# Forward pass of Toeplitz, ConvNeXt and window-attention layers on eight maps

A Trainium2 kernel in Tile, and a series of changes to it. Each change is traced through the code, then its result is given.

Two Toeplitz token-mixing layers run as Python generators that `weave` interleaves: `tno_qv` projects normalized tokens into the DRAM tiles `qvs`, `tno_toeplitz` multiplies them by decay matrices and stores sums into `o`, and `tno_out` gates and projects those sums, adds the input and stores the next activations. TensorE does the products in PSUM through four two-bank `bank2` tiles, VectorE and ScalarE normalize, gate and evacuate, and DMA queues load and store through SBUF tags such as `t6`, `t8` and `t4` with three slots each. Group-norm scales and shifts stay in constant SBUF tiles, one per layer input, written pair by pair by `pair_gn_finish`. A ConvNeXt block and window attention follow. The framework derives the waits between conflicting accesses from the order in which the code emits them, so the order in which `weave` advances the generators decides what each load sees.

## The inputs

The reference program's inputs, by name, type and shape:

~~~text
x: float32 [8, 56, 56, 192]
L0_conv_p_w: float32 [576, 192]
L0_conv_p_b: float32 [576]
L0_conv_q_w: float32 [576, 192]
L0_conv_q_b: float32 [576]
L0_conv_v_w: float32 [576, 192]
L0_conv_v_b: float32 [576]
L0_conv_o_w: float32 [192, 576]
L0_conv_o_b: float32 [192]
L0_conv_slope: float32 [1, 576]
L0_conv_t1_w0: float32 [32, 1]
L0_conv_t1_b0: float32 [32]
L0_conv_t1_ws: float32 [3, 32, 32]
L0_conv_t1_bs: float32 [3, 32]
L0_conv_t1_wo: float32 [576, 32]
L0_conv_t1_bo: float32 [576]
L0_conv_t2_w0: float32 [32, 1]
L0_conv_t2_b0: float32 [32]
L0_conv_t2_ws: float32 [3, 32, 32]
L0_conv_t2_bs: float32 [3, 32]
L0_conv_t2_wo: float32 [576, 32]
L0_conv_t2_bo: float32 [576]
L1_conv_p_w: float32 [576, 192]
L1_conv_p_b: float32 [576]
L1_conv_q_w: float32 [576, 192]
L1_conv_q_b: float32 [576]
L1_conv_v_w: float32 [576, 192]
L1_conv_v_b: float32 [576]
L1_conv_o_w: float32 [192, 576]
L1_conv_o_b: float32 [192]
L1_conv_slope: float32 [1, 576]
L1_conv_t1_w0: float32 [32, 1]
L1_conv_t1_b0: float32 [32]
L1_conv_t1_ws: float32 [3, 32, 32]
L1_conv_t1_bs: float32 [3, 32]
L1_conv_t1_wo: float32 [576, 32]
L1_conv_t1_bo: float32 [576]
L1_conv_t2_w0: float32 [32, 1]
L1_conv_t2_b0: float32 [32]
L1_conv_t2_ws: float32 [3, 32, 32]
L1_conv_t2_bs: float32 [3, 32]
L1_conv_t2_wo: float32 [576, 32]
L1_conv_t2_bo: float32 [576]
L2_conv_dw_kernel: float32 [7, 7, 1, 192]
L2_conv_dw_bias: float32 [192]
L2_conv_ln_gamma: float32 [192]
L2_conv_ln_beta: float32 [192]
L2_conv_w0: float32 [192, 768]
L2_conv_b0: float32 [768]
L2_conv_w1: float32 [768, 192]
L2_conv_b1: float32 [192]
L2_conv_gamma: float32 [192]
L3_conv_Wq: float32 [192, 192]
L3_conv_Wk: float32 [192, 192]
L3_conv_Wv: float32 [192, 192]
L3_conv_Wfc: float32 [192, 192]
L3_conv_bfc: float32 [192]
L3_conv_pos_embedding: float32 [13, 13]
~~~

## The kernel

This version passes the check below. Parts that the changes do not touch are left out, as marked.

~~~python
import math
from contextlib import ExitStack
import numpy as np
import concourse.bacc as bacc
import concourse.bass as bass
import concourse.tile as tile
from concourse import mybir
from concourse.bass_utils import run_bass_kernel_spmd
from concourse.masks import make_identity
F32 = mybir.dt.float32
AF = mybir.ActivationFunctionType
ALU = mybir.AluOpType
AX = mybir.AxisListType
PSUM = bass.MemoryType.PSUM
DRAM = bass.MemoryType.DRAM
B, H, W, C = 8, 56, 56, 192
T = H * W
HALF = [slice(0, 64), slice(64, 128)]
CH = 96
TT = 448
NT = T // TT
D1 = 576
DC = 64
GN_EPS = 1e-5
def view(ap, offset, dims):
    return bass.AP(ap.tensor, ap.offset + offset, [ap.ap[0], *dims])
def chunked(ap):
    return ap.rearrange("(k p) t -> p k t", p=CH)
class Net:
    def __init__(self, ctx, tc, dram, inputs):
        self.tc, self.nc, self.dram, self.inp = tc, tc.nc, dram, inputs
        nc = self.nc
        self.const = ctx.enter_context(tc.tile_pool(name="const", bufs=1))
        self.ident = self.const.tile([128, 128], F32, name="ident")
        make_identity(nc, self.ident)
        self.pmat = self.const.tile([128, 6, 128], F32, name="pmat")
        nc.sync.dma_start(self.pmat, inputs["pmat"])
        self.gneps = self.const.tile([128, 1], F32, name="gneps")
        nc.gpsimd.memset(self.gneps, GN_EPS)
    def gn_apply(self, out, x, gn, b, k):
        self.nc.vector.tensor_scalar(
            out, x, gn[:, k, b, 0:1], gn[:, k, b, 1:2], ALU.mult, ALU.add
        )
    def pair_gn_tile(self, name):
        return self.const.tile([128, B // 2, 3, 2], F32, name=name)
    def pair_gn_finish(self, pool, st, gn, j):
        nc = self.nc
        mv = pool.tile([128, 3, 2], F32, name="gn_mv", bufs=2)
        for k in range(3):
            nc.vector.bn_aggr(mv[:, k, :], st[:, k].rearrange("p t s -> p (t s)"))
        def grouped(v):
            ps = self.bank2()[:, 0]
            for m, o, i, n in (
                (0, 0, 0, 2), (1, 0, 2, 1), (2, 1, 2, 1), (3, 2, 2, 1), (4, 2, 0, 1), (5, 2, 1, 1)
            ):
                nc.tensor.matmul(
                    ps[:, o : o + n],
                    self.pmat[:, m, :],
                    v[:, i : i + n],
                    start=m == 0,
                    stop=m == 5,
                )
            return ps[:, :3]
        mean = pool.tile([128, 3], F32, name="gn_mean", bufs=2)
        nc.vector.tensor_copy(mean, grouped(mv[:, :, 0]))
        dev = pool.tile([128, 3], F32, name="gn_dev", bufs=2)
        nc.vector.tensor_sub(dev, mv[:, :, 0], mean)
        nc.vector.tensor_mul(dev, dev, dev)
        nc.vector.tensor_add(dev, dev, mv[:, :, 1])
        std = pool.tile([128, 3], F32, name="gn_std", bufs=2)
        nc.scalar.activation(std, grouped(dev), AF.Sqrt, bias=self.gneps)
        nc.vector.reciprocal(gn[:, j, :, 0], std)
        nc.vector.scalar_tensor_tensor(
            gn[:, j, :, 1], mean, -1.0, gn[:, j, :, 0], ALU.mult, ALU.mult
        )
    def load_pair(self, to, xs, j, tok):
        self.nc.sync.dma_start(to, xs[j, :, :, tok].rearrange("k p t -> p k t"))
    def store_pair(self, xs, j, tok, of):
        self.nc.gpsimd.dma_start(xs[j, :, :, tok].rearrange("k p t -> p k t"), of)
    def store_samples(self, xs, j, tok, of):
        for s in range(2):
            self.nc.gpsimd.dma_start(xs[j + 4 * s, 0:128, tok], of[:, s, :])
            self.nc.gpsimd.dma_start(xs[j + 4 * s, 128:C, tok], of[HALF[s], 2, :])
    def decay_tables(self, L, p, tables):
        nc, inp = self.nc, self.inp
        tv = p.tile([32, 111], F32, name="tv", bufs=1)
        nc.sync.dma_start(tv, inp["tvec"])
        pows = []
        for c in range(5):
            m = min(128, D1 - 128 * c)
            sl = p.tile([128, 1], F32, name="sl")
# ... lines 92 to 94 left out
            pw = p.tile([128, 64], F32, name="pw", bufs=5)
            nc.gpsimd.memset(pw[:m, 0:1], 1.0)
            n = 1
            while n < 64:
                nc.vector.tensor_scalar(
                    pw[:m, n : 2 * n], pw[:m, 0:n], sl[:m], None, ALU.mult
                )
                n *= 2
                if n < 64:
                    sq = p.tile([128, 1], F32, name="sl")
                    nc.vector.tensor_mul(sq[:m], sl[:m], sl[:m])
                    sl = sq
            pows.append(pw)
        for d in range(2):
            t = f"{L}_t{d + 1}"
            w0 = p.tile([32, 2], F32, name="w0")
            nc.sync.dma_start(w0[:, 0:1], inp[f"{t}_w0"])
            nc.sync.dma_start(w0[:, 1:2], inp[f"{t}_b0"])
            ws = p.tile([32, 3, 32], F32, name="ws")
            nc.sync.dma_start(ws, inp[f"{t}_ws"])
            bs = p.tile([32, 3], F32, name="bs")
            nc.sync.dma_start(bs, inp[f"{t}_bs"])
            wo = p.tile([32, D1], F32, name="wo")
            nc.sync.dma_start(wo, inp[f"{t}_wo"])
            bo = p.tile([128, 5], F32, name="bo")
            nc.sync.dma_start(bo, inp[f"{t}_bo"])
            h = p.tile([32, 111], F32, name="h")
            nc.vector.tensor_scalar(h, tv, w0[:, 0:1], w0[:, 1:2], ALU.mult, ALU.add)
            nc.vector.tensor_scalar(h, h, 0.0, None, ALU.max)
            for i in range(3):
                hp = self.bank2()[:32, 0, :111]
                nc.tensor.matmul(hp, ws[:, i, :], h, start=True, stop=True)
                h = p.tile([32, 111], F32, name="h")
                nc.vector.tensor_scalar(h, hp, bs[:, i : i + 1], 0.0, ALU.add, ALU.max)
            for c in range(5):
                m = min(128, D1 - 128 * c)
                ap = self.bank2()[:, 0, :111]
                nc.tensor.matmul(
                    ap[:m], wo[:, 128 * c : 128 * c + m], h, start=True, stop=True
                )
                a = p.tile([128, 112], F32, name="a")
                nc.gpsimd.memset(a[:m, 111:112], 0.0)
                back = view(pows[c][:m], 55, [[-1, 55]])
                for lo, hi, dec in ((0, 55, back), (55, 111, pows[c][:m, 0:56])):
                    nc.vector.scalar_tensor_tensor(
                        view(a[:m], 110 - lo, [[-1, hi - lo]]),
                        ap[:m, lo:hi],
                        bo[:m, c : c + 1],
                        dec,
                        ALU.add,
                        ALU.mult,
                    )
                nc.sync.dma_start(tables[d][128 * c : 128 * c + m, :], a[:m])
    def input_stats(self, xs, gn, j0, p):
        nc = self.nc
        for j in (j0, j0 + 1):
            st = self.tp.tile([128, 3, 14, 6], F32, name="st", bufs=2)
            for t in range(NT):
                x = p.tile([128, 3, TT], F32, name="x", bufs=7)
                self.load_pair(x, xs, j, slice(t * TT, (t + 1) * TT))
                for k in range(3):
                    nc.vector.bn_stats(st[:, k, t, :], x[:, k, :])
            self.pair_gn_finish(self.tp, st[:, :, :NT], gn, j)
    def tno_qv(self, L, j0, xs, gn, qv):
        nc, p, inp = self.nc, self.tp, self.inp
        GT = 256
        wb = p.tile([128, 3, 2 * D1], F32, name="wq", bufs=1)
        w, bias = wb[:, 0:2], wb[:, 2]
        nc.sync.dma_start(w, inp[f"{L}_qv"])
        nc.sync.dma_start(bias, inp[f"{L}_qvb"])
        def load(g):
            t0, n = g * GT, min(GT, T - g * GT)
            x = p.tile([128, 2, 3, GT], F32, name="t6")
            of = xs[j0 : j0 + 2, :, :, t0 : t0 + n].rearrange("j k p t -> p (j k) t")
            nc.sync.dma_start(x[:, :, :, :n].rearrange("p j k t -> p (j k) t"), of)
            return x, t0, n
        def normalize(x, t0, n):
            for j in range(2):
                for k in range(3):
                    nc.scalar.activation(
                        x[:, j, k, :n],
                        x[:, j, k, :n],
                        AF.Identity,
                        bias=gn[:, j0 + j, k, 1:2],
                        scale=gn[:, j0 + j, k, 0:1],
                    )
        def unit(x, s, m, c0, n, z):
            pps = [(c, min(256, n - c), self.bank2()) for c in range(0, n, 256)]
            for part in range(2):
                for c, k, pp in pps:
                    for j in range(2):
                        for b in range(2):
                            rows = HALF[b] if part else slice(0, 128)
                            nc.tensor.matmul(
                                pp[:m, b, 256 * j : 256 * j + k],
                                x[rows, j, 2 if part else b, s : s + m],
                                w[rows, part, c0 + c : c0 + c + k],
                                start=part == 0 and j == 0,
                                stop=part == 1 and j == 1,
                            )
            for c, k, pp in pps:
                nc.vector.tensor_add(
                    z[:m, c : c + k, :],
                    view(pp[:m], 0, [[1, k], [256, 4]]),
                    view(bias[:m], c0 + c, [[1, k], [0, 4]]),
                )
        def multiply(m, n, z, at, c0):
# ... lines 202 to 204 left out
            prod = p.tile([128, 4, DC * 4], F32, name="t4")
# ... lines 206 to 210 left out
                    qv[2 * n0 : 2 * n0 + 2 * k, at : at + m, :].rearrange("n t e -> t n e"),
                    prod[:m, :k].rearrange("p n (h e) -> p (n h) e", h=2),
                )
            ]
        stores = []
        groups = -(-T // GT)
        loaded = [load(0)]
        yield 0.0
        loaded.append(load(1))
        normalize(*loaded[0])
        late = None
        for g in range(groups):
            x, t0, n = loaded.pop(0)
            for s in range(0, n, 128):
                m = min(128, n - s)
                for c0 in range(0, 2 * D1, 512):
                    k = min(512, 2 * D1 - c0)
                    z = p.tile([128, 512, 4], F32, name="t8")
                    unit(x, s, m, c0, k, z)
# ... lines 230 to 232 left out
                    late = (m, k, z, t0 + s, c0)
                    if c0 == 0 and s == 0 and g + 2 < groups:
                        loaded.append(load(g + 2))
                    if c0 == 512 and s + 128 >= n and g + 1 < groups:
                        normalize(*loaded[0])
                    yield 5.3 * k / 512
        multiply(*late)
        stores[0]()
    def tno_toeplitz(self, j0, tables, qv, o):
        nc, p = self.nc, self.tz
        PR = H // 2
        def load(n):
            blk, d = divmod(n, 2)
            q = p.tile([128, H, 128], F32, name="q", bufs=2)
            if d == 0:
                for half, eng in ((0, nc.sync), (1, nc.scalar)):
                    of = qv[2 * blk + half, :T].rearrange("(h w) e -> w h e", w=W)
                    eng.dma_start(q[64 * half : 64 * half + W], of)
            else:
                of = qv[2 * blk : 2 * blk + 2].rearrange("n (h w) e -> (n h) (w e)", w=W)
                nc.scalar.dma_start(q.rearrange("p i e -> p (i e)"), of)
            return q
        def matrices(n):
            blk, d = divmod(n, 2)
            tab = tables[d]
            for half in range(2):
                at = tab.offset + (blk * DC + 32 * half) * 112
                src = bass.AP(tab.tensor, at, [[1, H], [112, 32], [1, H]])
                to = self.tms[n % 2][64 * half : 64 * half + H, : 32 * H]
                nc.scalar.dma_start(to.rearrange("p (c w) -> p c w", w=H), src)
        def along(n, q, ot, g):
            tm = self.tms[n % 2]
            pt = self.bank2()
            for j in range(4):
                c = 4 * g + j
                for s in range(2):
                    for r in range(2):
                        rows = slice(64 * r, 64 * r + 56)
                        nc.tensor.matmul(
                            pt[64 * s : 64 * s + 64, r, j * 112 : (j + 1) * 112],
# ... lines 273 to 281 left out
        def turned(d, ot, s, r, i0, n):
            pz = self.bank2().rearrange("p k (i q) -> p (k i) q", q=128)
            for i in range(n):
                at = (r * PR + i0 + i) * 128
                nc.tensor.transpose(pz[:, i, :120], ot[:120, at : at + 128], self.ident[:120, :120])
            if d == 0:
                to = view(s, r * T + i0 * W + 55, [[W, n], [PR * W, 2], [-1, W]])
                nc.vector.tensor_copy(to, view(pz, 0, [[128, n], [64, 2], [1, 56]]))
            else:
                to = view(s, r * T + 55 * W + i0, [[-W, H], [PR, 2], [1, n]])
                nc.vector.tensor_add(to, to, view(pz, 0, [[1, 56], [64, 2], [128, n]]))
        def store(blk, s, half):
            for b in range(4):
                part, row = divmod(blk * DC + 32 * half, 128)
                if part < 4:
                    part += b // 2 * 4
                else:
                    part, row = 8, row + b // 2 * 64
                to = o[j0 + b % 2, part, row : row + 32, :]
                nc.gpsimd.dma_start(to, s[32 * b : 32 * b + 32, half, :])
        NS = 2 * (D1 // DC)
        loaded = []
        for n in range(2):
            loaded.append(load(n))
            matrices(n)
        late = []
        for n in range(NS):
            blk, d = divmod(n, 2)
            q = loaded.pop(0)
            ot = p.tile([128, 2 * PR * 128], F32, name="ot", bufs=1)
            if d == 0:
                s = p.tile([128, 2, T], F32, name="s", bufs=1)
            for g in range(8):
                along(n, q, ot, g)
                if g % 4 == 3:
                    if g == 7 and n + 2 < NS:
                        loaded.append(load(n + 2))
                        matrices(n + 2)
                    yield 3.2
                    for f in late:
                        store(*f)
                    late = []
            for u in range(8):
                turned(d, ot, s, u // 4, u % 4 * 7, 7)
                if u % 4 == 3:
                    yield 3.2
                    for f in late:
                        store(*f)
                    late = [(blk, s, u // 4)] if d == 1 else []
        for f in late:
            store(*f)
    def tno_out(self, L, j0, xs, gn, o, ys, gn_next):
        nc, p, inp = self.nc, self.tp, self.inp
        N = 224
        wo = p.tile([128, 2 * D1 + 5 * C + 7], F32, name="wo", bufs=1)
        pw = wo[:, : 2 * D1].rearrange("p (k c) -> p k c", k=2)
        ow = wo[:, 2 * D1 : 2 * D1 + 5 * C].rearrange("p (k c) -> p k c", k=5)
        pb, ob = wo[:, 2 * D1 + 5 * C : -2], wo[:, -2:]
        for to, name in ((pw, "pw"), (ow, "ow"), (pb, "pb"), (ob, "ob")):
            nc.sync.dma_start(to, inp[f"{L}_{name}"])
        def load_x(j, t):
            x = p.tile([128, 3, 2 * N], F32, name="t6")
            self.load_pair(x, xs, j, slice(t * N, (t + 2) * N))
            return x
        def load_s(j, t):
            s = p.tile([128, 9, N], F32, name="t8")
            nc.sync.dma_start(s, o[j, :, :, t * N : (t + 1) * N].rearrange("k p t -> p k t"))
            return s
        def normalize(j, x):
            xn = p.tile([128, 3, N], F32, name="t4")
            for k in range(3):
                nc.vector.tensor_scalar(
                    xn[:, k, :], x[:, k, :], gn[:, j, k, 0:1], gn[:, j, k, 1:2], ALU.mult, ALU.add
                )
            return xn
        def step(now, before, after):
            if now:
                xn, s = now[5], now[3]
                gs = [self.bank2() for i in range(2)]
            if before:
                g = before[3]
            P = self.bank2()
            po2, rem = P[:, 0, 256 : 256 + N], P[:, 1, 256 : 256 + N]
            mm = nc.tensor.matmul
            if now:
                for c in range(4):
                    for b in range(2):
                        mm(
                            gs[c // 2][:, b, c % 2 * 256 : c % 2 * 256 + N],
                            pw[:, 0, 128 * c : 128 * c + 128],
                            xn[:, b],
                            start=c % 2 == 0,
                            stop=False,
                        )
            if before:
                for b in range(2):
                    for c in range(4):
                        mm(P[:, b, :N], ow[:, c, 0:128], g[:, 4 * b + c], start=c == 0, stop=False)
            if now:
                for c in range(4):
                    for b in range(2):
                        mm(
                            gs[c // 2][:, b, c % 2 * 256 : c % 2 * 256 + N],
                            pw[HALF[b], 1, 128 * c : 128 * c + 128],
                            xn[HALF[b], 2],
                            start=False,
                            stop=c % 2 == 1,
                        )
            if before:
                for b in range(2):
                    mm(P[:, b, :N], ow[HALF[b], 4, 0:128], g[HALF[b], 8], start=False, stop=b == 1 and not now)
            if now:
                for b in range(2):
                    mm(rem[HALF[b]], pw[:, 0, 512:D1], xn[:, b], start=not before, stop=False)
            if before:
                for c in range(4):
                    for b in range(2):
                        mm(po2[HALF[b]], ow[:, c, 128:C], g[:, 4 * b + c], start=False, stop=False)
            for b in range(2):
                if now:
                    mm(rem[HALF[b]], pw[HALF[b], 1, 512:D1], xn[HALF[b], 2], start=False, stop=True)
                if before:
                    e = 1 - b
                    mm(po2[HALF[e]], ow[HALF[e], 4, 128:C], g[HALF[e], 8], start=False, stop=True)
            if now:
                for i in range(2):
                    pg = p.tile([128, 2, 2, N], F32, name="t4")
                    for c in range(2):
                        nc.scalar.activation(
                            pg[:, c],
                            view(gs[i], c * 256, [[512, 2], [1, N]]),
                            AF.Silu,
                            bias=pb[:, 2 * i + c : 2 * i + c + 1],
                        )
                    to = view(s, 2 * i * N, [[N, 2], [4 * N, 2], [1, N]])
                    nc.vector.tensor_mul(to, to, pg)
            xn = normalize(*after) if after else None
            if before:
                j, t, x, g, st, _ = before
                y = g[:, 0:3]
                nc.vector.scalar_tensor_tensor(
                    y[:, 0:2], P[:, :, :N], ob[:, 0:1], x[:, 0:2], ALU.add, ALU.add
                )
                nc.vector.scalar_tensor_tensor(y[:, 2], po2, ob[:, 1:2], x[:, 2], ALU.add, ALU.add)
            if now:
                pg = p.tile([128, N], F32, name="t4")
                nc.scalar.activation(pg, rem, AF.Silu, bias=pb[:, 4:5])
                nc.vector.tensor_mul(s[:, 8], s[:, 8], pg)
            if before:
                for k in range(3):
                    nc.vector.bn_stats(st[:, k, t, :], y[:, k, :])
                self.store_pair(ys, j, slice(t * N, (t + 1) * N), y)
                if t == T // N - 1:
                    self.pair_gn_finish(p, st, gn_next, j)
            return xn
        tiles = [(j, t) for j in (j0, j0 + 1) for t in range(T // N)]
        before = None
        x2 = load_x(*tiles[0])
        s = load_s(*tiles[0])
        yield 0.0
        xn = normalize(j0, x2[:, :, :N])
        for n, (j, t) in enumerate(tiles):
            if t == 0:
                st = p.tile([128, 3, T // N, 6], F32, name="st", bufs=2)
            x = x2[:, :, t % 2 * N : t % 2 * N + N]
            now = (j, t, x, s, st, xn)
            after = None
            if n + 1 < len(tiles):
                if t % 2 == 0 and n + 2 < len(tiles):
                    x2_next = load_x(*tiles[n + 2])
                s = load_s(*tiles[n + 1])
                if t % 2:
                    x2 = x2_next
                at = (t + 1) % 2 * N
                after = tiles[n + 1][0], x2[:, :, at : at + N]
            xn = step(now, before, after)
            before = now
            yield 10.7
        step(None, before, None)
    def tno_layers(self, x0, x1, x2, gn):
        tc, nc = self.tc, self.nc
        LS = ("L0", "L1")
        tables = [
            [self.dram.tile([D1, 112], F32, name=f"{L}_tab{d}") for d in range(2)] for L in LS
        ]
        qvs = {
            j0: self.dram.tile([D1 // 32, 64 * W, 128], F32, name=f"qv{j0}") for j0 in (0, 2)
        }
        o = [self.dram.tile([B // 2, 9, 128, T], F32, name=f"{L}_sum") for L in LS]
        x = (x0, x1, x2)
        with ExitStack() as ctx:
            self.tp = ctx.enter_context(tc.tile_pool(name="tp", bufs=3))
            ps = ctx.enter_context(tc.tile_pool(name="tn_ps", bufs=4, space=PSUM))
            self.bank2 = lambda: ps.tile([128, 2, 512], F32, name="bank2")
            Q = lambda i, j0: self.tno_qv(LS[i], j0, x[i], gn[i], qvs[j0])
            O = lambda i, j0: self.tno_out(LS[i], j0, x[i], gn[i], o[i], x[i + 1], gn[i + 1])
            TZ = lambda i, j0: self.tno_toeplitz(j0, tables[i], qvs[j0], o[i])
            QT, OT, TT_ = 25 * 2.25 * 5.3, 28 * 10.7, 72 * 3.2
            def weave(lane, steps=None, after=None, lo=0.04, hi=0.92):
                lane = [*lane, *([(after, 0)] if after else [])]
                total, done, given = sum(t for _, t in lane), 0.0, 0.0
                for n, (gen, t) in enumerate(lane[: -1 if after else None]):
                    end = done + 0.9 * t
                    for dt in gen:
                        done += dt
                        if done > end and n + 1 < len(lane):
                            if n + 2 == len(lane) and after:
                                for more in steps or ():
                                    pass
                            next(lane[n + 1][0])
                            end = math.inf
                        want = (done / total - lo) / (hi - lo) * TT_
                        while steps is not None and given < want:
                            more = next(steps, None)
                            if more is None:
                                break
                            given += more
                for more in steps or ():
                    pass
            with tc.tile_pool(name="tab", bufs=2) as tab:
                self.input_stats(x0, gn[0], 0, tab)
                self.decay_tables("L0", tab, tables[0])
                first = Q(0, 0)
                for n in range(20):
                    next(first)
                self.input_stats(x0, gn[0], 2, tab)
                none = tab.tile([112, 512], F32, name="none", bufs=1)
                nc.gpsimd.memset(none, 0.0)
                for qv in qvs.values():
                    to = qv[:, T:].rearrange("n (p k) e -> p n (k e)", p=112)
                    nc.gpsimd.dma_start(to, view(none, 0, [[0, D1 // 32], [1, 512]]))
                self.decay_tables("L1", tab, tables[1])
                lanes = [[(first, QT)], [(Q(0, 2), QT)], [(O(0, 0), OT), (Q(1, 0), QT)]]
                lanes += [[(O(0, 2), OT), (Q(1, 2), QT)], [(O(1, 0), OT)], [(O(1, 2), OT)]]
                weave(lanes[0], after=lanes[1][0][0])
            self.tz = ctx.enter_context(tc.tile_pool(name="tz", bufs=1))
            self.tms = []
            for i in range(2):
                tm = self.tz.tile([120, 32 * H + 8], F32, name=f"tm{i}")
                nc.gpsimd.memset(tm, 0.0)
                self.tms.append(tm)
            for n, tz in enumerate((TZ(0, 0), TZ(0, 2), TZ(1, 0), TZ(1, 2), None)):
                weave(lanes[n + 1], tz, lanes[n + 2][0][0] if tz else None)
    def convnext(self, L, xs, gn, ys, gn_next, gnd):
        nc, tc, inp = self.nc, self.tc, self.inp
        PR = H // 2
        PO = PR + 1
        with ExitStack() as outer:
            p0 = outer.enter_context(tc.tile_pool(name="cn", bufs=1))
            one = lambda name, shape: p0.tile(shape, F32, name=name)
# ... lines 532 to 545 left out
            def conv(j0):
                with tc.tile_pool(name="cv", bufs=2) as p, tc.tile_pool(
                    name="cv_ps", bufs=2, space=PSUM
                ) as ps:
                    def tokens(part):
                        n = 1 if part else 2
                        xts = [p.tile([112, PO, DC, 4], F32, name="xt") for i in range(n)]
                        for xt in xts:
                            nc.gpsimd.memset(xt[:, 0], 0.0)
                        for t in range(NT):
                            tok = slice(t * TT, (t + 1) * TT)
                            x = p.tile([128, 4, TT], F32, name="x")
                            for j in range(2):
                                for s in range(2):
                                    if part and s == 0:
                                        nc.sync.dma_start(x[:, j, :], xs[j0 + j, 2, :, tok])
                                    elif not part:
                                        nc.sync.dma_start(x[:, 2 * j + s, :], xs[j0 + j, s, :, tok])
                            for i in range(2 * n):
                                j, k = (i, 2) if part else (i // 2, i % 2)
                                nc.scalar.activation(
                                    x[:, i, :],
                                    x[:, i, :],
                                    AF.Identity,
                                    bias=gn[:, j0 + j, k, 1:2],
                                    scale=gn[:, j0 + j, k, 0:1],
                                )
                            for i in range(0, 4, 2):
                                pt = ps.tile([112, 2, 512], F32, name="pt")
                                for r in range(2):
                                    for k in range(2 * n):
# ... lines 577 to 580 left out
                                        )
                                for k, xt in enumerate(xts):
                                    to = xt[:, 4 * t + i + 1 : 4 * t + i + 3]
                                    of = view(pt, 64 * k, [[512, 2], [1, DC], [64 * n, 4]])
                                    if k:
                                        nc.scalar.copy(to, of)
                                    else:
                                        nc.vector.tensor_copy(to, of)
                        return xts
                    def block(c0, xt):
                        for g in range(0, DC, 8):
                            pc = ps.tile([112, 8, 128], F32, name="pc")
                            for i in range(8):
                                c = c0 + g + i
                                if i % 4 == 0:
                                    cm = p.tile([128, 4, 4, 112], F32, name="cm", bufs=4)
# ... lines 597 to 620 left out
            def mlp(j0):
                with tc.tile_pool(name="ml", bufs=2) as p, tc.tile_pool(
                    name="ml_ps", bufs=1, space=PSUM
                ) as ps:
                    self.bank2 = lambda: ps.tile([128, TT], F32, name="pp", bufs=4)[:, None, :]
                    mv = p.tile([112, PO, 4, 2], F32, name="mv", bufs=1)
                    rstd = p.tile([112, PO, 4], F32, name="rstd", bufs=1)
                    ych = y.rearrange("p m j c -> p m (j c)")
                    def stats(m0, m1):
                        for m in range(m0, m1):
                            for b in range(4):
                                st = p.tile([112, 6], F32, name="ln_st", bufs=4)
                                nc.vector.bn_stats(st, ych[:, m, b * C : (b + 1) * C])
                                nc.vector.bn_aggr(mv[:, m, b, :], st)
                        nc.scalar.activation(
                            rstd[:, m0:m1, :], mv[:, m0:m1, :, 1], AF.Sqrt, bias=eps[:112]
                        )
                        nc.vector.reciprocal(rstd[:, m0:m1, :], rstd[:, m0:m1, :])
                    def normalize(m):
                        for b in range(4):
                            v = ych[:, m, b * C : (b + 1) * C]
                            nc.vector.tensor_scalar(
                                v, v, mv[:, m, b, 0:1], rstd[:, m, b : b + 1], ALU.subtract, ALU.mult
                            )
                    def channels(t, j):
                        z = p.tile([128, 3, TT], F32, name="z")
                        for k in range(3):
                            pz = ps.tile([128, 512], F32, name="pz")
# ... lines 649 to 656 left out
                            if t == 0:
                                pz = ps.tile([128, 512], F32, name="pz")
# ... lines 659 to 661 left out
                    Z = (0, 2, 1)
                    def expand(t, j, z):
                        h = p.tile([128, 2, 6, TT], F32, name="h")
                        for n in range(3):
                            flip = n % 2
                            cs = (2 * n, 2 * n + 1)
                            phs = {(c, s): ps.tile([128, TT], F32, name="pp", bufs=4) for c in cs for s in range(2)}
# ... lines 669 to 683 left out
                    def pieces(t):
                        return [(0, (8 * t - 1) * W, TT)] if t else [(0, 55 * W, W), (W, 0, TT - W)]
                    def contract(t, j, h, st):
                        x = p.tile([128, 3, TT], F32, name="x")
                        for to, at, n in pieces(t):
                            self.load_pair(x[:, :, to : to + n], xs, j, slice(at, at + n))
                        po = [ps.tile([128, TT], F32, name=f"po{k}") for k in range(3)]
# ... lines 691 to 700 left out
                        o = p.tile([128, 3, TT], F32, name="o")
# ... lines 702 to 719 left out
                    sts = [p.tile([128, 3, NT, 6], F32, name=f"st{j}", bufs=1) for j in range(2)]
# ... lines 721 to 736 left out
    def attention(self, L, xs, gnd, ys, vd):
        nc, tc, inp = self.nc, self.tc, self.inp
        HT = T // 8
        ST = HT // 4
        HR = HT * 6
        WR = 49
        NG = 3
        with tc.tile_pool(name="at", bufs=2) as p, tc.tile_pool(
            name="at_ps", bufs=4, space=PSUM
        ) as ps:
            one = lambda name, shape: p.tile(shape, F32, name=name, bufs=1)
            bank2 = lambda: ps.tile([128, 2, 512], F32, name="bank2")
# ... lines 749 to 769 left out
            NE = 5
# ... lines 771 to 776 left out
            def project(b, hh):
                raw = p.tile([CH, 2, 4, 7, W], F32, name="raw", bufs=3)
# ... lines 779 to 786 left out
                xr = p.tile([CH, 2, 4 * 7, W], F32, name="xr", bufs=1)
# ... lines 788 to 799 left out
                v = p.tile([128, 4, 24, 32], F32, name="v", bufs=2)
                for i in range(4):
# ... lines 802 to 811 left out
                    vs = p.tile([ST, 2, 2 * C], F32, name="vs", bufs=3)
# ... lines 813 to 827 left out
                for m in range(2):
                    yield
                    f = p.tile([128, HR + 16], F32, name=f"f{m}", bufs=2)
# ... lines 831 to 854 left out
            def scores(hh, g, i, qf, kf):
# ... lines 856 to 881 left out
                mx = p.tile([128, 16], F32, name="mx", bufs=6)
# ... lines 883 to 885 left out
                sm = p.tile([128, 16], F32, name="sm", bufs=6)
# ... lines 887 to 890 left out
            def weighted(g, es, v, ot):
                po = bank2()
                for i in range(2):
# ... lines 894 to 901 left out
                    et = p.tile([113, 8, 113], F32, name="et", bufs=3)
# ... lines 903 to 925 left out
            def out(b, hh, raw, ot):
# ... lines 927 to 946 left out
                for i in range(4):
                    r = 14 * i + 7 * hh + 3
                    for a, n in ((0, 7),) if r + 7 <= H else ((0, H - r), (H - r, 7 - H + r)):
# ... lines 950 to 953 left out
                        )
            def step(gen):
                try:
                    next(gen)
                except StopIteration as end:
                    return end.value
                return None
# ... lines 961 to 966 left out
            for n, (b, hh) in enumerate(units):
# ... lines 968 to 970 left out
                ot = p.tile([128, HR], F32, name="ot")
# ... lines 972 to 987 left out
def acts(dram, name, shape=(C, T)):
    return [dram.tile(list(shape), F32, name=f"{name}_{b}") for b in range(B)]
def _col5(v):
    return np.concatenate([v, np.zeros(64, v.dtype)]).reshape(5, 128).T
def pairs(x):
    a, b = x[: B // 2], x[B // 2 :]
    return np.stack([a[:, :128], b[:, :128], np.concatenate([a[:, 128:], b[:, 128:]], 1)], 1)
# ... lines 995 to 1038 left out
def attention_arrays(L, g):
    a = {f"{L}_{n}": g(n) for n in ("Wq", "Wk", "Wv", "Wfc")}
    a[f"{L}_bfc"] = g("bfc").reshape(2, CH).T
    at = np.arange(49)
    by = at[None] // 7 - at[:, None] // 7 + 6, at[None] % 7 - at[:, None] % 7 + 6
    pos = np.zeros((128, 49), np.float32)
    pos[0:49] = pos[64:113] = g("pos_embedding")[by]
    a[f"{L}_pos"] = pos
    return a
def masks():
    off = np.float32(-1e30)
    at = np.arange(49)
    parted = lambda late: np.where(late[:, None] == late[None], np.float32(0.0), off)
    lower, right = parted(at // 7 >= 4), parted(at % 7 >= 4)
    m = np.zeros((128, 3, 8, 49), np.float32)
    m[0:49, 1, 7] = right
    m[64:113, 2] = lower[:, None]
    return m
# ... lines 1057 to 1071 left out
def kernel(**inputs):
# ... lines 1073 to 1084 left out
    inp = {
        n[3:]: nc.dram_tensor(n, a.shape, F32, kind="ExternalInput").ap() for n, a in arrays.items()
    }
    out = nc.dram_tensor("out", (B, C, T), F32, kind="ExternalOutput").ap()
    with tile.TileContext(nc) as tc, ExitStack() as ctx:
        dram = ctx.enter_context(tc.tile_pool(name="dram", bufs=1, space=DRAM))
        net = Net(ctx, tc, dram, inp)
        gn = [net.pair_gn_tile(f"gn{i}") for i in range(4)]
        gnd = dram.tile([B * C, 2], F32, name="gnd")
        x0 = inp["x"]
        x1, x2 = (dram.tile([B // 2, 3, 128, T], F32, name=f"x{i}") for i in (1, 2))
        x3 = dram.tile([B, C, T], F32, name="x3")
# ... lines 1097 to 1104 left out
~~~

## The check

Each version is built for the chip and then run in the instruction-level simulator with its race detector on. The run must end, and the outputs must be finite and agree with the reference within bounds. A version can fail by a data race (a PSUM bank conflict among them), a semaphore race, a deadlock, NaN or inf, wrong values, a read of memory that it has not written, or a refusal by the build. The simulator fills memory that was never written with NaN and refuses most reads of bytes that still belong to an earlier tile. Tile gives a tile its slot at its first write; tiles of one tag take their slots in the order in which the code first writes them, while other ready work may be reordered; a deadlock over slots is found when the kernel is built.

## Change 1, to the kernel above

~~~diff
--- before.py
+++ after.py
@@ -485,9 +485,6 @@
                     for dt in gen:
                         done += dt
                         if done > end and n + 1 < len(lane):
-                            if n + 2 == len(lane) and after:
-                                for more in steps or ():
-                                    pass
                             next(lane[n + 1][0])
                             end = math.inf
                         want = (done / total - lo) / (hi - lo) * TT_
~~~

The change removes from `weave` the loop that ran the remaining `steps` before the `after` generator is started, leaving only the loop at the end of `weave`. Two things are to be checked: whether every part of `o` that the first `load_s` of `tno_out` reads has been stored by `tno_toeplitz` by then, and whether `tno_toeplitz` has read all of `qvs[j0]` before a later `tno_qv` overwrites it.

`o` has nine parts of 128 rows. In `store`, `blk` 8 gives channels 512 and 544, so all of part 8 comes from the two stores of that block. `tno_toeplitz` yields four times for each of 18 values of `n`, and both stores follow the 72nd yield. In the `weave` of `Q(0, 2)` with `TZ(0, 0)`, `total` is 298.125 and `end` is 268.3125. At `done` = 267.65, `want` is 224.58, so 71 steps of 3.2 have been given. The next yield makes `done` 272.95, and `next(lane[n + 1][0])` runs before the `while` loop. `O(0, 0)` emits `load_s` while part 8 has no store.

The loop at the end of `weave` still drains `steps`, and an early-started `tno_qv` only loads. `TZ(0, 0)` has therefore read `qvs[0]` before `Q(1, 0)` stores into it, and this place holds.

For part 8 the load comes first in program order, so the stores wait for it. It reads 128 rows of 224 never-written tokens, NaN in the simulator, for `s`.

Verdict: it produces NaN or inf.

Result: the version produced NaN or inf.

~~~text
NonfiniteError: L0_sum_91 has 28672 nan elements, 11.11111111111111%
~~~

## Change 2, to the kernel above

~~~diff
--- before.py
+++ after.py
@@ -214,9 +214,7 @@
             ]
         stores = []
         groups = -(-T // GT)
-        loaded = [load(0)]
-        yield 0.0
-        loaded.append(load(1))
+        loaded = [load(0), load(1)]
         normalize(*loaded[0])
         late = None
         for g in range(groups):
@@ -339,24 +337,26 @@
         pb, ob = wo[:, 2 * D1 + 5 * C : -2], wo[:, -2:]
         for to, name in ((pw, "pw"), (ow, "ow"), (pb, "pb"), (ob, "ob")):
             nc.sync.dma_start(to, inp[f"{L}_{name}"])
-        def load_x(j, t):
-            x = p.tile([128, 3, 2 * N], F32, name="t6")
-            self.load_pair(x, xs, j, slice(t * N, (t + 2) * N))
-            return x
-        def load_s(j, t):
+        def load(j, t):
+            tok = slice(t * N, (t + 1) * N)
+            x6 = p.tile([128, 2, 3, N], F32, name="t6")
+            self.load_pair(x6[:, 0], xs, j, tok)
             s = p.tile([128, 9, N], F32, name="t8")
-            nc.sync.dma_start(s, o[j, :, :, t * N : (t + 1) * N].rearrange("k p t -> p k t"))
-            return s
-        def normalize(j, x):
-            xn = p.tile([128, 3, N], F32, name="t4")
+            nc.sync.dma_start(s, o[j, :, :, tok].rearrange("k p t -> p k t"))
+            return x6, s
+        def normalize(j, x6):
             for k in range(3):
                 nc.vector.tensor_scalar(
-                    xn[:, k, :], x[:, k, :], gn[:, j, k, 0:1], gn[:, j, k, 1:2], ALU.mult, ALU.add
+                    x6[:, 1, k, :],
+                    x6[:, 0, k, :],
+                    gn[:, j, k, 0:1],
+                    gn[:, j, k, 1:2],
+                    ALU.mult,
+                    ALU.add,
                 )
-            return xn
         def step(now, before, after):
             if now:
-                xn, s = now[5], now[3]
+                xn, s = now[2][:, 1], now[3]
                 gs = [self.bank2() for i in range(2)]
             if before:
                 g = before[3]
@@ -415,10 +415,11 @@
                         )
                     to = view(s, 2 * i * N, [[N, 2], [4 * N, 2], [1, N]])
                     nc.vector.tensor_mul(to, to, pg)
-            xn = normalize(*after) if after else None
+            if after:
+                normalize(*after)
             if before:
-                j, t, x, g, st, _ = before
-                y = g[:, 0:3]
+                j, t, x6, g, st = before
+                x, y = x6[:, 0], g[:, 0:3]
                 nc.vector.scalar_tensor_tensor(
                     y[:, 0:2], P[:, :, :N], ob[:, 0:1], x[:, 0:2], ALU.add, ALU.add
                 )
@@ -433,28 +434,19 @@
                 self.store_pair(ys, j, slice(t * N, (t + 1) * N), y)
                 if t == T // N - 1:
                     self.pair_gn_finish(p, st, gn_next, j)
-            return xn
         tiles = [(j, t) for j in (j0, j0 + 1) for t in range(T // N)]
         before = None
-        x2 = load_x(*tiles[0])
-        s = load_s(*tiles[0])
-        yield 0.0
-        xn = normalize(j0, x2[:, :, :N])
+        ahead = load(*tiles[0])
+        normalize(j0, ahead[0])
         for n, (j, t) in enumerate(tiles):
             if t == 0:
                 st = p.tile([128, 3, T // N, 6], F32, name="st", bufs=2)
-            x = x2[:, :, t % 2 * N : t % 2 * N + N]
-            now = (j, t, x, s, st, xn)
+            now = (j, t, *ahead, st)
             after = None
             if n + 1 < len(tiles):
-                if t % 2 == 0 and n + 2 < len(tiles):
-                    x2_next = load_x(*tiles[n + 2])
-                s = load_s(*tiles[n + 1])
-                if t % 2:
-                    x2 = x2_next
-                at = (t + 1) % 2 * N
-                after = tiles[n + 1][0], x2[:, :, at : at + N]
-            xn = step(now, before, after)
+                ahead = load(*tiles[n + 1])
+                after = tiles[n + 1][0], ahead[0]
+            step(now, before, after)
             before = now
             yield 10.7
         step(None, before, None)
@@ -477,19 +469,11 @@
             O = lambda i, j0: self.tno_out(LS[i], j0, x[i], gn[i], o[i], x[i + 1], gn[i + 1])
             TZ = lambda i, j0: self.tno_toeplitz(j0, tables[i], qvs[j0], o[i])
             QT, OT, TT_ = 25 * 2.25 * 5.3, 28 * 10.7, 72 * 3.2
-            def weave(lane, steps=None, after=None, lo=0.04, hi=0.92):
-                lane = [*lane, *([(after, 0)] if after else [])]
+            def weave(lane, steps=None, lo=0.04, hi=0.92):
                 total, done, given = sum(t for _, t in lane), 0.0, 0.0
-                for n, (gen, t) in enumerate(lane[: -1 if after else None]):
-                    end = done + 0.9 * t
+                for gen, _ in lane:
                     for dt in gen:
                         done += dt
-                        if done > end and n + 1 < len(lane):
-                            if n + 2 == len(lane) and after:
-                                for more in steps or ():
-                                    pass
-                            next(lane[n + 1][0])
-                            end = math.inf
                         want = (done / total - lo) / (hi - lo) * TT_
                         while steps is not None and given < want:
                             more = next(steps, None)
@@ -511,17 +495,18 @@
                     to = qv[:, T:].rearrange("n (p k) e -> p n (k e)", p=112)
                     nc.gpsimd.dma_start(to, view(none, 0, [[0, D1 // 32], [1, 512]]))
                 self.decay_tables("L1", tab, tables[1])
-                lanes = [[(first, QT)], [(Q(0, 2), QT)], [(O(0, 0), OT), (Q(1, 0), QT)]]
-                lanes += [[(O(0, 2), OT), (Q(1, 2), QT)], [(O(1, 0), OT)], [(O(1, 2), OT)]]
-                weave(lanes[0], after=lanes[1][0][0])
+                weave([(first, QT)])
             self.tz = ctx.enter_context(tc.tile_pool(name="tz", bufs=1))
             self.tms = []
             for i in range(2):
                 tm = self.tz.tile([120, 32 * H + 8], F32, name=f"tm{i}")
                 nc.gpsimd.memset(tm, 0.0)
                 self.tms.append(tm)
-            for n, tz in enumerate((TZ(0, 0), TZ(0, 2), TZ(1, 0), TZ(1, 2), None)):
-                weave(lanes[n + 1], tz, lanes[n + 2][0][0] if tz else None)
+            weave([(Q(0, 2), QT)], TZ(0, 0))
+            weave([(O(0, 0), OT), (Q(1, 0), QT)], TZ(0, 2))
+            weave([(O(0, 2), OT), (Q(1, 2), QT)], TZ(1, 0))
+            weave([(O(1, 0), OT)], TZ(1, 2))
+            weave([(O(1, 2), OT)])
     def convnext(self, L, xs, gn, ys, gn_next, gnd):
         nc, tc, inp = self.nc, self.tc, self.inp
         PR = H // 2
~~~

The change drops the early starts from `weave` and its generators, loads `x` one tile at a time, and keeps the normalized copy in the second half of the `t6` tile. Two things are to be checked: whether three slots each of `t6` and `t8` cover the `before`, `now` and `ahead` tiles without a deadlock, and whether `tno_toeplitz` has stored all of `o` before `load` reads it.

`tno_out` takes one `t6` and one `t8` tile per token tile. In iteration `n`, `load` takes tile n+1 while tile n is `now` and tile n-1 is `before`: three of each. Tile n+2 is requested in the next iteration. By then `step` has emitted the last readers of tile n-1: `scalar_tensor_tensor` on `x6[:, 0]`, and the `bn_stats` and `store_pair` of `y`. None of them needs tile n+2, so the fourth request waits only on earlier work. The normalized copy fits the same tile: 2 × 3 × 224 = 1344 floats, below the 1536 of a `tno_qv` tile. Each `tno_qv` or `tno_out` generator is exhausted before the next of them begins, so their loads never mix.

`TZ(0, 0)` runs beside `Q(0, 2)`, and `for more in steps or ():` at the end of `weave` runs it through its trailing `store` calls. The body of `O(0, 0)` starts only in the following `weave`. In the same way `TZ(0, 2)`, `TZ(1, 0)` and `TZ(1, 2)` are drained one call before `O(0, 2)`, `O(1, 0)` and `O(1, 2)`. Every store precedes its load in program order, so the load waits for it.

Verdict: it passes the check.

Result: the version passed the check.

## Change 3, to the kernel above

~~~diff
--- before.py
+++ after.py
@@ -214,9 +214,7 @@
             ]
         stores = []
         groups = -(-T // GT)
-        loaded = [load(0)]
-        yield 0.0
-        loaded.append(load(1))
+        loaded = [load(0), load(1)]
         normalize(*loaded[0])
         late = None
         for g in range(groups):
~~~

The change removes the first `yield 0.0` of `tno_qv`, so its first `next` runs both loads, `normalize` and the first `unit`. Two things are to be checked: whether `gn` is written for both `j0` and `j0 + 1` before an early-started `normalize` reads it, and whether the single `wq` slot can be released while that `unit` comes ahead of the previous generator's remaining units in `bank2` order.

In the `weave` of `O(0, 0)` and `Q(1, 0)`, `end` is 0.9 · 299.6 = 269.64. The yields of 10.7 pass it at the 26th, 278.2, and `next` enters `Q(1, 0)` with tiles 26 and 27 of `O(0, 0)` still to come. `normalize` now runs inside that `next` and reads `gn[:, j0 + j, k, 1:2]` of `gn[1]` for pairs 0 and 1. `pair_gn_finish` writes pair 0 in the step after tile 13. It writes pair 1 only in the closing `step(None, before, None)`, since `t == T // N - 1` there belongs to tile 27. The read comes first in program order, so it does not wait for that write.

`wq` has one slot. `Q(0, 2)` was exhausted in the previous `weave`, so its units precede the request of `Q(1, 0)`. The only direct follow-on, `first` then `Q(0, 2)`, starts nothing early: 20 yields are already taken, and the remaining 215.975 never exceeds 268.3125. That slot is released in order.

ScalarE thus takes its scale and bias for pair 1 from bytes of `gn[1]` that nothing has written.

Verdict: it reads memory that it has not written, or goes out of bounds.

Result: the version read memory that it had not written, or went out of bounds.

~~~text
RuntimeError: Attempt to read data for sbuf tensor gn1_70 (id: 10) accessed memory that's uninitialized
~~~

## Change 4, on top of change 2

~~~diff
--- before.py
+++ after.py
@@ -158,10 +158,11 @@
     def tno_qv(self, L, j0, xs, gn, qv):
         nc, p, inp = self.nc, self.tp, self.inp
         GT = 256
-        wb = p.tile([128, 3, 2 * D1], F32, name="wq", bufs=1)
-        w, bias = wb[:, 0:2], wb[:, 2]
-        nc.sync.dma_start(w, inp[f"{L}_qv"])
-        nc.sync.dma_start(bias, inp[f"{L}_qvb"])
+        if j0 == 0:
+            self.wq = p.tile([128, 3, 2 * D1], F32, name="wq", bufs=1)
+            nc.sync.dma_start(self.wq[:, 0:2], inp[f"{L}_qv"])
+            nc.sync.dma_start(self.wq[:, 2], inp[f"{L}_qvb"])
+        w, bias = self.wq[:, 0:2], self.wq[:, 2]
         def load(g):
             t0, n = g * GT, min(GT, T - g * GT)
             x = p.tile([128, 2, 3, GT], F32, name="t6")
~~~

The change allocates and loads `wq` only in the `tno_qv` call with `j0 == 0` and lets the call with `j0 == 2` reuse it through `self.wq`. Two things are to be checked: whether `self.wq` holds the weights of the right layer when each generator body first runs, and whether the L1 load into the single `wq` slot waits for the last L0 `unit` that reads it.

A generator body runs only when it is first advanced, and in the version it starts from `weave` exhausts each generator of its lane before the next. The bodies therefore begin in the order `Q(0, 0)`, `Q(0, 2)`, `Q(1, 0)`, `Q(1, 2)`. `Q(0, 0)` begins at `next(first)`, binds `self.wq` and loads `L0_qv` and `L0_qvb`. `Q(0, 2)` begins after `weave([(first, QT)])` and takes the same tile. `Q(1, 0)` begins after `O(0, 0)` is exhausted and rebinds `self.wq` with the L1 arrays, and `Q(1, 2)` follows in the next `weave`. Each body keeps local `w` and `bias`, so a later rebinding does not reach it. The layers match.

The tag `wq` has one slot, and it is requested twice, once per layer. The L0 tile is read by 75 units of `Q(0, 0)` and 75 of `Q(0, 2)`, in `nc.tensor.matmul` through `w` and in `nc.vector.tensor_add` through `bias`. All 150 are emitted before `Q(1, 0)` makes its request, and a slot is released only after every access to its tile. The L1 DMAs wait for the last of them, and no L0 unit waits for an L1 load, so the slot changes hands without a circle.

Verdict: it passes the check.

Result: the version passed the check.

## Change 5, on top of change 4

~~~diff
--- before.py
+++ after.py
@@ -470,11 +470,19 @@
             O = lambda i, j0: self.tno_out(LS[i], j0, x[i], gn[i], o[i], x[i + 1], gn[i + 1])
             TZ = lambda i, j0: self.tno_toeplitz(j0, tables[i], qvs[j0], o[i])
             QT, OT, TT_ = 25 * 2.25 * 5.3, 28 * 10.7, 72 * 3.2
-            def weave(lane, steps=None, lo=0.04, hi=0.92):
+            def weave(lane, steps=None, after=None, lo=0.04, hi=0.92):
+                lane = [*lane, *([(after, 0)] if after else [])]
                 total, done, given = sum(t for _, t in lane), 0.0, 0.0
-                for gen, _ in lane:
+                for n, (gen, t) in enumerate(lane[: -1 if after else None]):
+                    end = done + 0.9 * t
                     for dt in gen:
                         done += dt
+                        if done > end and n + 1 < len(lane):
+                            if n + 2 == len(lane) and after:
+                                for more in steps or ():
+                                    pass
+                            next(lane[n + 1][0])
+                            end = math.inf
                         want = (done / total - lo) / (hi - lo) * TT_
                         while steps is not None and given < want:
                             more = next(steps, None)
~~~

The change restores to `weave` the early start of a lane's next generator and the `after` argument, while its callers and the generators stay as they are. Two things are to be checked: whether `tno_out` has written `gn` for both pairs before the early-started `tno_qv` runs `normalize`, and whether the three `t6` slots can serve that generator's first three loads alongside the unfinished `tno_out` without a deadlock.

`weave([(O(0, 0), OT), (Q(1, 0), QT)], TZ(0, 2))` is the first call with a second generator. `end` is 269.64, and the 26th `yield 10.7` (278.2) starts `Q(1, 0)`; tile 25 is then `before` and tile 26 is loaded. `pair_gn_finish` writes pair 1 of `gn[1]` only in the closing `step(None, before, None)`, so `normalize` reads it unwritten. That fault needs a run, and the slots stop the build first.

`tno_qv` reaches its first yield only after `load(0)`, `load(1)` and, behind the first `unit`, `load(g + 2)`: q0, q1 and q2. Of three `t6` slots, q0 takes tile 24's and q1 takes tile 25's once tile 26's step has read tile 25. q2 needs tile 26, q0 or q1 to leave.

Tile 26 is last read by `scalar_tensor_tensor` in tile 27's step, with `P`. The `bank2` tile `P` is first written after `gs`, whose matmuls read tile 27, and tile 27's `t6` is first written after q2. q0 and q1 await later units, whose `bank2` tiles come behind that same `gs`. Every holder waits on q2, and q2 waits on them.

Verdict: it deadlocks.

Result: the version deadlocked.

~~~text
DeadlockException: Deadlock detected!
Tile wo_16107 (needed by I-16108, InstDMACopy from kernel.py::340) is waiting for a slot of tag 'wo' (without tag= or offset=, a tile's tag is its name) of pool 'tp' (bufs=1); all of that tag's slots are held by wo_8367.
Tile q_12474 (needed by I-12475, InstDMACopy from kernel.py::252) is waiting for a slot of tag 'q' (without tag= or offset=, a tile's tag is its name) of pool 'tz' (bufs=2); all of that tag's slots are held by q_11657, q_12021.
Tile t6_12128 (needed by I-12129, InstDMACopy from kernel.py::170) is waiting for a slot of tag 't6' (without tag= or offset=, a tile's tag is its name) of pool 'tp' (bufs=3); all of that tag's slots are held by t6_12026, t6_12096, t6_12098.
If the tiles on a line above must be live at the same time, raise bufs= for their tag or give some of them another tag.
[cut]
~~~
